# Gated linear recurrence over time with residual add, conditioned initial state

A Trainium2 kernel in raw Bass, and a series of changes to it. Each change is traced through the code, then its result is given.

The kernel treats 128 batch rows as 32 groups of four, 512 tokens per group, and every engine runs its own program: a prologue, a loop of seven trips over four groups, and a tail. Sync loads x into four `x_tile` slots and stores results from them; tensor transposes x and the weights, projects high and low halves into `logit_bank[h % 2][kind]`, and transposes hidden states back. Scalar computes sigmoids, logarithms and exponentials, gpsimd adds the two gates, and vector forms low halves, normalises, scans over time and adds x. Almost all ordering comes from semaphores that count 128-wide chunks, with thresholds `quarters(it, k, more)` equal to 16*it + 4*k + more. While one group is projected, the recurrence of the group before it runs and x of the group after it is transposed.

## The reference

~~~python
import numpy as np
import jax
import jax.numpy as jnp
def _softmax(x, axis=-1):
    return jax.nn.softmax(x, axis=axis)
def _gelu(x):
    return jax.nn.gelu(x, approximate=True)
def _silu(x):
    return jax.nn.silu(x)
def _sigmoid(x):
    return jax.nn.sigmoid(x)
def _layernorm(x, axis=-1, eps=1e-05):
    m = jnp.mean(x, axis=axis, keepdims=True)
    v = jnp.var(x, axis=axis, keepdims=True)
    return (x - m) / jnp.sqrt(v + eps)
def _scatter_add(tgt, idx, src, axis=0):
    return tgt.at[idx].add(src)
def _segment_sum(src, seg, n):
    return jax.ops.segment_sum(src, seg, n)
kernel_name = 'mk_cond_resid_d1_seqx_r2_372cbf'
def setup_inputs(seed: int=0):
    np.random.seed(seed)
    _w = jnp.asarray
    def _rec_inputs():
        import jax
        import jax.numpy as jnp
        _rk = jax.random.key(seed)
        x = -0.0003929 + 0.9999 * jax.random.normal(jax.random.fold_in(_rk, 1), (128, 128, 512), jnp.float32)
        _lenS = 128 - jax.random.randint(jax.random.fold_in(_rk, 7), (128,), 0, max(1, 128 // 4) + 1, jnp.int32)
        _lenS2 = 128 - jax.random.randint(jax.random.fold_in(_rk, 8), (128,), 0, max(1, 128 // 4) + 1, jnp.int32)
        cond_1024 = 0.00782532 + 1.00527 * jax.random.normal(jax.random.fold_in(_rk, 11), (128, 512), jnp.float32)
        return (x, cond_1024)
    x, cond_1024 = _rec_inputs()
    def _L0_cond_setup():
        import jax, jax.numpy as jnp
        import numpy as np
        EPS = 1e-08
        key = jax.random.key(seed)
        ks = jax.random.split(key, 8)
        B, S, D, H = (8, 1024, 512, 512)
        scale = 1.0 / np.sqrt(D)
        return {'input_seq': jax.random.normal(ks[0], (B, S, D), dtype=jnp.float32), 'initial_hidden': jax.random.normal(ks[1], (B, H), dtype=jnp.float32), 'W_f': jax.random.normal(ks[2], (H, D), dtype=jnp.float32) * scale, 'b_f': jnp.zeros((H,), dtype=jnp.float32), 'W_i': jax.random.normal(ks[3], (H, D), dtype=jnp.float32) * scale, 'b_i': jnp.zeros((H,), dtype=jnp.float32), 'W_h': jax.random.normal(ks[4], (H, D), dtype=jnp.float32) * scale, 'b_h': jnp.zeros((H,), dtype=jnp.float32)}
    _L0_cond_all = _L0_cond_setup()
    _L0_cond_in = {k: v for k, v in _L0_cond_all.items() if k in ('W_f', 'b_f', 'W_i', 'b_i', 'W_h', 'b_h')}
    del _L0_cond_all
    return {'x': x, 'cond_1024': cond_1024, 'L0_cond_W_f': _L0_cond_in['W_f'], 'L0_cond_b_f': _L0_cond_in['b_f'], 'L0_cond_W_i': _L0_cond_in['W_i'], 'L0_cond_b_i': _L0_cond_in['b_i'], 'L0_cond_W_h': _L0_cond_in['W_h'], 'L0_cond_b_h': _L0_cond_in['b_h']}
def reference(x, cond_1024, L0_cond_W_f, L0_cond_b_f, L0_cond_W_i, L0_cond_b_i, L0_cond_W_h, L0_cond_b_h):
    import jax
    import jax.numpy as jnp
    def _L0_cond_ref(input_seq, initial_hidden, W_f, b_f, W_i, b_i, W_h, b_h):
        import jax, jax.numpy as jnp
        import numpy as np
        EPS = 1e-08
        forget_gate = jax.nn.sigmoid(jnp.einsum('bsd,hd->bsh', input_seq, W_f) + b_f)
        input_gate = jax.nn.sigmoid(jnp.einsum('bsd,hd->bsh', input_seq, W_i) + b_i)
        gate_sum = forget_gate + input_gate + EPS
        forget_norm = forget_gate / gate_sum
        input_norm = input_gate / gate_sum
        candidate = jnp.einsum('bsd,hd->bsh', input_seq, W_h) + b_h
        new_info = input_norm * candidate
        log_ret = jnp.log(forget_norm + EPS)
        log_cumprod = jnp.cumsum(log_ret, axis=1)
        B, _, H = log_cumprod.shape
        padded = jnp.concatenate([jnp.zeros((B, 1, H), dtype=log_cumprod.dtype), log_cumprod], axis=1)
        scaling = jnp.exp(log_cumprod[:, -1:, :] - padded[:, :-1, :])
        hidden = jnp.cumsum(scaling * new_info, axis=1)
        hidden = hidden + jnp.exp(log_cumprod) * initial_hidden[:, None, :]
        return hidden
    x = x + _L0_cond_ref(x, cond_1024, L0_cond_W_f, L0_cond_b_f, L0_cond_W_i, L0_cond_b_i, L0_cond_W_h, L0_cond_b_h)
    return x
_drawn_inputs = setup_inputs
def setup_inputs(seed=0):
    import zlib
    import numpy as np
    out = dict(_drawn_inputs(seed))
    spreads = {'L0_cond_b_f': (0.0, 2.0), 'L0_cond_b_i': (0.0, 2.0), 'L0_cond_b_h': (0.0, 2.0)}
    factors = {'L0_cond_W_f': 3.734, 'L0_cond_W_i': 3.713}
    for name, (base, spread) in spreads.items():
        noise = np.random.default_rng([zlib.crc32(name.encode()), seed]).standard_normal(out[name].shape)
        drawn = base * np.exp(spread * noise) if base else spread * noise
        out[name] = jnp.asarray(drawn.astype(out[name].dtype))
    for name, factor in factors.items():
        out[name] = (out[name] * factor).astype(out[name].dtype)
    return out
~~~

## The kernel

This version passes the check below.

~~~python
from contextlib import ExitStack
import concourse.bass as bass
from concourse import mybir
P = 128
F32 = mybir.dt.float32
F32R = mybir.dt.float32r
ALU = mybir.AluOpType
ACT = mybir.ActivationFunctionType
BATCH, TIME, DIM = 128, 128, 512
HIDDEN = 512
GB = 4
GROUPS = BATCH // GB
TOK = GB * TIME
KC = DIM // P
HC = HIDDEN // P
PAD = TIME + 1
SLOTS = 4
EPS = 1e-8
FORGET, INPUT, CAND = range(3)
assert TIME == P and TOK == 512 and GROUPS % SLOTS == 0 and KC == HC == GB == 4
def build(nc, x, cond, w_f, b_f, w_i, b_i, w_h, b_h, out):
    ctx = ExitStack()
    with ctx:
        def sb(name, shape, dt=F32):
            return ctx.enter_context(nc.sbuf_tensor(name, shape, dt))
        def bank(name):
            return ctx.enter_context(nc.psum_tensor(name, [P, TOK], F32))
        def sem(name):
            return ctx.enter_context(nc.semaphore(name))
        x_tile = [sb(f"x_tile{s}", [P, GB, DIM]) for s in range(SLOTS)]
        xt_high = [sb(f"xt_high{s}", [P, KC, TOK], F32R) for s in range(2)]
        xt_low = [sb(f"xt_low{s}", [P, KC, TOK], F32R) for s in range(2)]
        wt_high = sb("wt_high", [P, 3, KC, HIDDEN], F32R)
        wt_low = sb("wt_low", [P, 3, KC, HIDDEN], F32R)
        forget = sb("forget", [P, HC, TOK])
        inp = sb("inp", [P, HC, TOK])
        norm = sb("norm", [P, HC, TOK])
        info = sb("info", [P, HC, TOK])
        log_ret = sb("log_ret", [P, HC, GB * PAD])
        cum_log = sb("cum_log", [P, HC, GB * PAD])
        decay = sb("decay", [P, HC, TOK])
        scaled = sb("scaled", [P, HC, TOK])
        keep_pad = sb("keep_pad", [P, GB * PAD])
        keep = sb("keep", [P, TOK])
        ident = sb("ident", [P, P])
        eps = sb("eps", [P, 1])
        cond_rows = sb("cond_rows", [BATCH, HIDDEN])
        cond_t = sb("cond_t", [P, HC, BATCH])
        cond_group = sb("cond_group", [P, HC, GB])
        bias_rows = sb("bias_rows", [3 * HC, P])
        bias = sb("bias", [P, 3 * HC])
        last_decay = x_tile[GROUPS % SLOTS]
        w_rows = [forget, inp, norm]
        logit_bank = [[bank(f"logits{s}_{k}") for k in range(3)] for s in range(2)]
        xt_bank = bank("xt_bank")
        ht_bank = bank("ht_bank")
        w_banks = [*logit_bank[1], ht_bank]
        first_banks = [xt_bank, *logit_bank[0]]
        last_banks = [ht_bank, *logit_bank[0]]
        x_loaded = [sem(f"x_loaded{s}") for s in range(SLOTS)]
        stored = [sem(f"stored{s}") for s in range(SLOTS)]
        last_stored = [sem(f"last_stored{b}") for b in range(GB)]
        w_loaded = [sem(f"w_loaded{h}") for h in range(HC)]
        small_loaded = [sem("bias_loaded"), sem("cond_loaded")]
        consts_zeroed = sem("consts_zeroed")
        ident_ready = sem("ident_ready")
        consts_ready = sem("consts_ready")
        small_transposed = sem("small_transposed")
        small_ready = sem("small_ready")
        w_transposed = sem("w_transposed")
        w_high_ready = sem("w_high_ready")
        w_low_ready = sem("w_low_ready")
        xt_ready = sem("xt_ready")
        x_high_ready = sem("x_high_ready")
        x_low_ready = sem("x_low_ready")
        logits_ready = [sem(f"logits_ready{k}") for k in range(3)]
        forget_ready = sem("forget_ready")
        input_ready = sem("input_ready")
        gate_sum_ready = sem("gate_sum_ready")
        cand_gated = sem("cand_gated")
        log_sum_ready = sem("log_sum_ready")
        recip_ready = sem("recip_ready")
        forget_normed = sem("forget_normed")
        info_ready = sem("info_ready")
        log_ret_ready = sem("log_ret_ready")
        cum_log_ready = sem("cum_log_ready")
        scaling_ready = sem("scaling_ready")
        cond_group_ready = sem("cond_group_ready")
        info_scaled = sem("info_scaled")
        info_summed = sem("info_summed")
        hidden_ready = sem("hidden_ready")
        ht_ready = sem("ht_ready")
        out_ready = sem("out_ready")
        def quarters(it, k, more=0):
            return it * (4 * SLOTS) + (4 * k + more)
        def decay_of(last_group):
            return last_decay if last_group else decay
        def seg(t, h):
            return t[:, h, :].rearrange("p (b s) -> p b s", s=PAD)
        block = ctx.enter_context(nc.Block())
        @block.sync
        def _(sp):
            def load(it, k):
                s = k % SLOTS
                first = it * (SLOTS * GB) + k * GB
                sp.dma_start(
                    x_tile[s][:, :, :], x[bass.ds(first, GB), :, :].rearrange("b s d -> s b d")
                ).then_inc(x_loaded[s], 16)
            def store(it, k):
                s = k % SLOTS
                first = it * (SLOTS * GB) + k * GB
                sp.wait_ge(out_ready, quarters(it, k, 4))
                sp.dma_start(
                    out[bass.ds(first, GB), :, :].rearrange("b s d -> s b d"), x_tile[s][:, :, :]
                ).then_inc(stored[s], 16)
            def store_last(it, k):
                for b in range(GB):
                    sp.wait_ge(out_ready, quarters(it, k, b + 1))
                    sp.dma_start(
                        out[GB * (it * SLOTS + k) + b, :, :], x_tile[k % SLOTS][:, b, :]
                    ).then_inc(last_stored[b], 16)
            def period(it, k, more):
                store(it, k - 1)
                if more:
                    sp.wait_ge(stored[(k - 1) % SLOTS], it * 16 + 16 * ((k - 1) // SLOTS + 1))
                    load(it, k + SLOTS - 1)
            def load_weights(h):
                for rows, w in zip(w_rows, (w_f, w_i, w_h)):
                    sp.dma_start(
                        rows[:, h, :], w[h * P : (h + 1) * P, :]
                    ).then_inc(w_loaded[h], 16)
            load_weights(0)
            load(0, 0)
            for k, b in enumerate((b_f, b_i, b_h)):
                sp.dma_start(
                    bias_rows[k * HC : (k + 1) * HC, :], b.rearrange("(c p) -> c p", p=P)
                ).then_inc(small_loaded[0], 16)
            for h in range(1, HC):
                load_weights(h)
            sp.dma_start(cond_rows[:, :], cond).then_inc(small_loaded[1], 16)
            for k in range(1, SLOTS):
                load(0, k)
            with sp.Fori(0, GROUPS // SLOTS - 1) as it:
                for k in range(1, SLOTS + 1):
                    period(it, k, True)
            for k in range(1, SLOTS):
                period(GROUPS // SLOTS - 1, k, False)
            store_last(GROUPS // SLOTS - 1, SLOTS - 1)
            for s in range(SLOTS):
                sp.wait_ge(stored[s], 16 * (GROUPS // SLOTS - (s == SLOTS - 1)))
            for b in range(GB):
                sp.wait_ge(last_stored[b], 16)
        @block.gpsimd
        def _(pool):
            nc.gpsimd.memset(ident[:, :], 0.0).then_inc(consts_zeroed, 1)
            pool.wait_ge(consts_zeroed, 1)
            nc.gpsimd.affine_select(
                out=ident[:, :], in_=ident[:, :], compare_op=ALU.not_equal, fill=1.0,
                base=0, pattern=[[-1, P]], channel_multiplier=1,
            ).then_inc(ident_ready, 1)
            def sum_gates(it, k, h, first=False):
                pool.wait_ge(input_ready, quarters(it, k, h + 1))
                if not first:
                    pool.wait_ge(info_ready, quarters(it, k, h - 3))
                nc.gpsimd.tensor_tensor(
                    norm[:, h, :], forget[:, h, :], inp[:, h, :], ALU.add
                ).then_inc(gate_sum_ready, 1)
            def take_cond(it, k, first=False):
                if first:
                    pool.wait_ge(small_ready, 2)
                else:
                    pool.wait_ge(hidden_ready, quarters(it, k))
                nc.gpsimd.tensor_copy(
                    cond_group[:, :, :], cond_t[:, :, bass.ds(it * (SLOTS * GB) + k * GB, GB)]
                ).then_inc(cond_group_ready, 1)
            def period(it, k, first=False):
                sum_gates(it, k, 0, first)
                sum_gates(it, k, 1, first)
                take_cond(it, k, first)
                sum_gates(it, k, 2, first)
                sum_gates(it, k, 3, first)
            period(0, 0, first=True)
            with pool.Fori(0, GROUPS // SLOTS - 1) as it:
                for k in range(1, SLOTS + 1):
                    period(it, k)
            for k in range(1, SLOTS):
                period(GROUPS // SLOTS - 1, k)
        @block.scalar
        def _(act):
            def split_high(it, k, c, source=xt_bank):
                act.wait_ge(xt_ready, quarters(it, k, c + 1))
                nc.scalar.copy(xt_high[k % 2][:, c, :], source[:, :]).then_inc(x_high_ready, 1)
            def recurrence(it, k, split, chunks=range(HC), last_group=False):
                decay = decay_of(last_group)
                nc.scalar.preload_act_table_set("natural_log_exp_and_others")
                for h in chunks:
                    act.wait_ge(gate_sum_ready, quarters(it, k, h + 1))
                    nc.scalar.activation(
                        norm[:, h, :], norm[:, h, :], ACT.Ln, bias=eps[:, 0:1]
                    ).then_inc(log_sum_ready, 1)
                for h in chunks:
                    act.wait_ge(log_sum_ready, quarters(it, k, h + 1))
                    nc.scalar.activation(
                        norm[:, h, :], norm[:, h, :], ACT.Exp, scale=-1.0
                    ).then_inc(recip_ready, 1)
                if split:
                    split_high(it, k + 2, 0)
                for h in chunks:
                    act.wait_ge(forget_normed, quarters(it, k, h + 1))
                    nc.scalar.activation(
                        seg(log_ret, h)[:, :, 1:PAD],
                        forget[:, h, :].rearrange("p (b s) -> p b s", s=TIME),
                        ACT.Ln, bias=eps[:, 0:1],
                    ).then_inc(log_ret_ready, 1)
                if last_group:
                    act.wait_ge(hidden_ready, quarters(it, k))
                    act.wait_ge(stored[GROUPS % SLOTS], 16 * (GROUPS // SLOTS))
                else:
                    act.wait_ge(ht_ready, quarters(it, k))
                for h in chunks:
                    act.wait_ge(cum_log_ready, quarters(it, k, h + 1))
                    cum = seg(cum_log, h)
                    nc.scalar.activation(
                        decay[:, h, :].rearrange("p (b s) -> p b s", s=TIME), cum[:, :, 1:PAD], ACT.Exp
                    )
                    for b in range(GB):
                        last = nc.scalar.activation(
                            scaled[:, h, b * TIME : (b + 1) * TIME], cum[:, b, 0:TIME],
                            ACT.Exp, bias=cum[:, b, TIME:PAD], scale=-1.0,
                        )
                    last.then_inc(scaling_ready, 1)
                if split:
                    split_high(it, k + 2, 1)
            def gates(it, k, split, chunks=range(HC)):
                nc.scalar.preload_act_table_set("sigmoid_and_others")
                for h in chunks:
                    for kind, gate, ready in ((FORGET, forget, forget_ready), (INPUT, inp, input_ready)):
                        act.wait_ge(logits_ready[kind], quarters(it, k, h + 1))
                        nc.scalar.activation(
                            gate[:, h, :], logit_bank[h % 2][kind][:, :], ACT.Sigmoid,
                            bias=bias[:, kind * HC + h : kind * HC + h + 1],
                        ).then_inc(ready, 1)
                    if split and h in (1, 2):
                        split_high(it, k + 1, h + 1)
            def weights_high(h):
                for kind in range(3):
                    n = 3 * h + kind
                    act.wait_ge(w_transposed, n + 1)
                    nc.scalar.copy(
                        wt_high[:, kind, :, h * P : (h + 1) * P],
                        w_banks[n % len(w_banks)][:, :].rearrange("p (c u) -> p c u", u=P),
                    ).then_inc(w_high_ready, 1)
            weights_high(0)
            for c in range(KC):
                split_high(0, 0, c, first_banks[c])
            weights_high(1)
            act.wait_ge(small_transposed, 1)
            nc.scalar.copy(bias[:, :], logit_bank[0][CAND][:, 0 : 3 * HC]).then_inc(small_ready, 1)
            weights_high(2)
            weights_high(3)
            act.wait_ge(small_transposed, 2)
            nc.scalar.copy(cond_t[:, :, :], xt_bank[:, :]).then_inc(small_ready, 1)
            for c in range(2):
                split_high(0, 1, c)
            act.wait_ge(small_ready, 1)
            act.wait_ge(consts_ready, 4)
            act.wait_ge(w_transposed, 3 * HC)
            gates(0, 0, True)
            with act.Fori(0, GROUPS // SLOTS - 1) as it:
                for k in range(1, SLOTS + 1):
                    recurrence(it, k - 1, True)
                    gates(it, k, True)
            last_it = GROUPS // SLOTS - 1
            for k in range(1, SLOTS - 1):
                recurrence(last_it, k - 1, True)
                gates(last_it, k, True)
            recurrence(last_it, SLOTS - 2, False)
            for chunks in ((0, 1), (2, 3)):
                gates(last_it, SLOTS - 1, False, chunks)
                recurrence(last_it, SLOTS - 1, False, chunks, last_group=True)
        @block.vector
        def _(dve):
            def split_low(it, k, c, source=xt_bank):
                dve.wait_ge(x_high_ready, quarters(it, k, c + 1))
                nc.vector.tensor_tensor(
                    xt_low[k % 2][:, c, :], source[:, :], xt_high[k % 2][:, c, :].bitcast(F32),
                    ALU.subtract,
                ).then_inc(x_low_ready, 1)
            def gate_candidate(it, k, h):
                dve.wait_ge(input_ready, quarters(it, k, h + 1))
                dve.wait_ge(logits_ready[CAND], quarters(it, k, h + 1))
                nc.vector.scalar_tensor_tensor(
                    info[:, h, :], logit_bank[h % 2][CAND][:, :],
                    bias[:, CAND * HC + h : CAND * HC + h + 1], inp[:, h, :], ALU.add, ALU.mult,
                ).then_inc(cand_gated, 1)
            def norm_forget(it, k, h):
                dve.wait_ge(recip_ready, quarters(it, k, h + 1))
                nc.vector.tensor_tensor(
                    forget[:, h, :], forget[:, h, :], norm[:, h, :], ALU.mult
                ).then_inc(forget_normed, 1)
            def norm_info(it, k, h):
                dve.wait_ge(cand_gated, quarters(it, k, h + 1))
                nc.vector.tensor_tensor(
                    info[:, h, :], info[:, h, :], norm[:, h, :], ALU.mult
                ).then_inc(info_ready, 1)
            def sum_logs(it, k, h):
                dve.wait_ge(log_ret_ready, quarters(it, k, h + 1))
                nc.vector.tensor_tensor_scan(
                    cum_log[:, h, :], keep_pad[:, :], log_ret[:, h, :], 0.0, ALU.mult, ALU.add
                ).then_inc(cum_log_ready, 1)
            def scale_info(it, k, h):
                dve.wait_ge(scaling_ready, quarters(it, k, h + 1))
                dve.wait_ge(info_ready, quarters(it, k, h + 1))
                nc.vector.tensor_tensor(
                    info[:, h, :], info[:, h, :], scaled[:, h, :], ALU.mult
                ).then_inc(info_scaled, 1)
            def sum_info(it, k, h):
                dve.wait_ge(info_scaled, quarters(it, k, h + 1))
                nc.vector.tensor_tensor_scan(
                    scaled[:, h, :], keep[:, :], info[:, h, :], 0.0, ALU.mult, ALU.add
                ).then_inc(info_summed, 1)
            def add_initial(it, k, h, last_group=False):
                decay = decay_of(last_group)
                dve.wait_ge(info_summed, quarters(it, k, h + 1))
                for b in range(GB):
                    t = slice(b * TIME, (b + 1) * TIME)
                    last = nc.vector.scalar_tensor_tensor(
                        decay[:, h, t], decay[:, h, t], cond_group[:, h, b : b + 1],
                        scaled[:, h, t], ALU.mult, ALU.add,
                    )
                last.then_inc(hidden_ready, 1)
            def add_x(it, k, b, source=ht_bank):
                dve.wait_ge(ht_ready, quarters(it, k, b + 1))
                nc.vector.tensor_tensor(
                    x_tile[k % SLOTS][:, b, :], source[:, :], x_tile[k % SLOTS][:, b, :], ALU.add
                ).then_inc(out_ready, 1)
            def period(it, k, split=True, last=False):
                for h in range(HC):
                    norm_forget(it, k - 1, h)
                if split:
                    split_low(it, k + 1, 0)
                for h in range(HC):
                    norm_info(it, k - 1, h)
                    sum_logs(it, k - 1, h)
                dve.wait_ge(cond_group_ready, it * SLOTS + k)
                scale_info(it, k - 1, 0)
                scale_info(it, k - 1, 1)
                sum_info(it, k - 1, 0)
                sum_info(it, k - 1, 1)
                add_initial(it, k - 1, 0)
                scale_info(it, k - 1, 2)
                add_initial(it, k - 1, 1)
                sum_info(it, k - 1, 2)
                scale_info(it, k - 1, 3)
                if split:
                    split_low(it, k + 1, 1)
                gate_candidate(it, k, 0)
                gate_candidate(it, k, 1)
                sum_info(it, k - 1, 3)
                add_initial(it, k - 1, 2)
                add_initial(it, k - 1, 3)
                if last:
                    half_recurrence(it, k, 0, (0, 1, 2, 3))
                    half_recurrence(it, k, 2, ())
                    return
                if split:
                    split_low(it, k + 1, 2)
                gate_candidate(it, k, 2)
                add_x(it, k - 1, 0)
                if split:
                    split_low(it, k + 1, 3)
                add_x(it, k - 1, 1)
                add_x(it, k - 1, 2)
                gate_candidate(it, k, 3)
                add_x(it, k - 1, 3)
            def half_recurrence(it, k, h, added):
                added = iter(added)
                def add_next():
                    for b in added:
                        add_x(it, k - 1, b)
                        return
                norm_forget(it, k, h)
                norm_forget(it, k, h + 1)
                for n in (h, h + 1):
                    if h:
                        gate_candidate(it, k, n)
                    sum_logs(it, k, n)
                for n in (h, h + 1):
                    norm_info(it, k, n)
                    add_next()
                dve.wait_ge(cond_group_ready, it * SLOTS + (k + 1))
                for n in (h, h + 1):
                    scale_info(it, k, n)
                    sum_info(it, k, n)
                    add_initial(it, k, n, last_group=True)
                    add_next()
            nc.vector.memset(keep_pad[:, :], 1.0).then_inc(consts_ready, 1)
            nc.vector.memset(keep[:, :], 1.0).then_inc(consts_ready, 1)
            nc.vector.memset(eps[:, :], EPS).then_inc(consts_ready, 1)
            nc.vector.memset(
                log_ret[:, :, :].rearrange("p h (b s) -> p (h b) s", s=PAD)[:, :, 0:1], 0.0
            ).then_inc(consts_ready, 1)
            dve.wait_ge(consts_ready, 2)
            nc.vector.memset(
                keep_pad[:, :].rearrange("p (b s) -> p b s", s=PAD)[:, :, 0:1], 0.0
            ).then_inc(consts_ready, 1)
            nc.vector.memset(
                keep[:, :].rearrange("p (b s) -> p b s", s=TIME)[:, :, 0:1], 0.0
            ).then_inc(consts_ready, 1)
            def weights_low(h):
                for kind in range(3):
                    n = 3 * h + kind
                    dve.wait_ge(w_high_ready, n + 1)
                    w = (slice(None), kind, slice(None), slice(h * P, (h + 1) * P))
                    nc.vector.tensor_tensor(
                        wt_low[w], w_banks[n % len(w_banks)][:, :].rearrange("p (c u) -> p c u", u=P),
                        wt_high[w].bitcast(F32), ALU.subtract,
                    ).then_inc(w_low_ready, 1)
            weights_low(0)
            for c in range(KC):
                split_low(0, 0, c, first_banks[c])
            for h in range(1, HC):
                weights_low(h)
            for c in range(2):
                split_low(0, 1, c)
            dve.wait_ge(consts_ready, 6)
            dve.wait_ge(small_ready, 1)
            gate_candidate(0, 0, 0)
            gate_candidate(0, 0, 1)
            split_low(0, 1, 2)
            gate_candidate(0, 0, 2)
            split_low(0, 1, 3)
            gate_candidate(0, 0, 3)
            with dve.Fori(0, GROUPS // SLOTS - 1) as it:
                for k in range(1, SLOTS + 1):
                    period(it, k)
            last_it = GROUPS // SLOTS - 1
            period(last_it, 1)
            period(last_it, 2)
            period(last_it, 3, split=False, last=True)
            for b in range(GB):
                add_x(last_it, SLOTS - 1, b, last_banks[b])
        @block.tensor
        def _(pe):
            def transpose_x(it, k, c, into=xt_bank):
                if c == 0:
                    pe.wait_ge(x_loaded[k % SLOTS], it * 16 + 16 * (k // SLOTS + 1))
                if k:
                    pe.wait_ge(x_low_ready, quarters(it, k, c))
                for b in range(GB):
                    last = nc.tensor.transpose(
                        into[:, b * TIME : (b + 1) * TIME],
                        x_tile[k % SLOTS][:, b, c * P : (c + 1) * P], ident[:, :],
                    )
                last.then_inc(xt_ready, 1)
            def transpose_hidden(it, k, b):
                if b == 0:
                    pe.wait_ge(hidden_ready, quarters(it, k, HC))
                if b:
                    pe.wait_ge(out_ready, quarters(it, k, b))
                for h in range(HC):
                    last = nc.tensor.transpose(
                        ht_bank[:, h * P : (h + 1) * P],
                        decay[:, h, b * TIME : (b + 1) * TIME], ident[:, :],
                    )
                last.then_inc(ht_ready, 1)
            def project(it, k, h, kind, first=False):
                if h == 0 and kind == FORGET:
                    pe.wait_ge(x_low_ready, quarters(it, k, KC))
                if first and h == 0:
                    pe.wait_ge(w_low_ready, kind + 1)
                if first and h == 1:
                    pe.wait_ge(w_low_ready, 3 * HC)
                if not first or h >= 2:
                    freed = (forget_ready, input_ready, cand_gated)[kind]
                    pe.wait_ge(freed, quarters(it, k, h - 1))
                high, low = xt_high[k % 2], xt_low[k % 2]
                units = slice(h * P, (h + 1) * P)
                for c in range(KC):
                    for n, (w, xt) in enumerate(((wt_high, high), (wt_high, low), (wt_low, high))):
                        last = nc.tensor.matmul(
                            logit_bank[h % 2][kind][:, :], w[:, kind, c, units], xt[:, c, :],
                            start=c == 0 and n == 0, stop=c == KC - 1 and n == 2,
                        )
                last.then_inc(logits_ready[kind], 1)
            def period(it, k, split=True):
                for h in range(HC):
                    project(it, k, h, FORGET)
                    if split:
                        transpose_x(it, k + 1, h)
                    if h == 3:
                        transpose_hidden(it, k - 1, 1)
                    project(it, k, h, INPUT)
                    if h == 3:
                        transpose_hidden(it, k - 1, 2)
                    project(it, k, h, CAND)
                    if h >= 2:
                        transpose_hidden(it, k - 1, 0 if h == 2 else 3)
            def transpose_weights(h):
                pe.wait_ge(w_loaded[h], 48)
                for kind in range(3):
                    n = 3 * h + kind
                    if n >= len(w_banks):
                        pe.wait_ge(w_low_ready, n - len(w_banks) + 1)
                    for c in range(KC):
                        last = nc.tensor.transpose(
                            w_banks[n % len(w_banks)][:, c * P : (c + 1) * P],
                            w_rows[kind][:, h, c * P : (c + 1) * P], ident[:, :],
                        )
                    last.then_inc(w_transposed, 1)
            pe.wait_ge(ident_ready, 1)
            transpose_weights(0)
            for c in range(KC):
                transpose_x(0, 0, c, first_banks[c])
            transpose_weights(1)
            pe.wait_ge(x_low_ready, KC)
            pe.wait_ge(small_loaded[0], 48)
            nc.tensor.transpose(
                logit_bank[0][CAND][:, 0 : 3 * HC], bias_rows[:, :], ident[0 : 3 * HC, 0 : 3 * HC]
            ).then_inc(small_transposed, 1)
            project(0, 0, 0, FORGET, first=True)
            transpose_weights(2)
            project(0, 0, 0, INPUT, first=True)
            transpose_weights(3)
            pe.wait_ge(small_loaded[1], 16)
            for h in range(HC):
                last = nc.tensor.transpose(
                    xt_bank[:, h * BATCH : (h + 1) * BATCH],
                    cond_rows[:, h * P : (h + 1) * P], ident[:, :],
                )
            last.then_inc(small_transposed, 1)
            pe.wait_ge(small_ready, 1)
            project(0, 0, 0, CAND, first=True)
            pe.wait_ge(small_ready, 2)
            transpose_x(0, 1, 0)
            for h in range(1, HC):
                project(0, 0, h, FORGET, first=True)
                transpose_x(0, 1, h)
                project(0, 0, h, INPUT, first=True)
                project(0, 0, h, CAND, first=True)
            with pe.Fori(0, GROUPS // SLOTS - 1) as it:
                for k in range(1, SLOTS + 1):
                    period(it, k)
            last_it = GROUPS // SLOTS - 1
            period(last_it, 1)
            period(last_it, 2)
            k = SLOTS - 1
            for h in range(2):
                for kind in (FORGET, INPUT, CAND):
                    project(last_it, k, h, kind)
            for h in range(2, HC):
                project(last_it, k, h, FORGET)
                transpose_hidden(last_it, k - 1, 2 * h - 4)
                project(last_it, k, h, INPUT)
                transpose_hidden(last_it, k - 1, 2 * h - 3)
            for h in range(2, HC):
                project(last_it, k, h, CAND)
            pe.wait_ge(cand_gated, quarters(last_it, k, HC))
            pe.wait_ge(out_ready, quarters(last_it, k))
            for h in range(HC):
                if h >= HC - 2:
                    pe.wait_ge(hidden_ready, quarters(last_it, k, h + 1))
                elif h == 0:
                    pe.wait_ge(hidden_ready, quarters(last_it, k, HC - 2))
                for b in range(GB):
                    last = nc.tensor.transpose(
                        last_banks[b][:, h * P : (h + 1) * P],
                        last_decay[:, h, b * TIME : (b + 1) * TIME], ident[:, :],
                    )
                    if h == HC - 1:
                        last.then_inc(ht_ready, 1)
_INS = ["x", "cond_1024", "L0_cond_W_f", "L0_cond_b_f", "L0_cond_W_i", "L0_cond_b_i", "L0_cond_W_h", "L0_cond_b_h"]
def kernel(**inputs):
    import numpy as _np
    import concourse.bacc as _bacc
    from concourse import mybir as _mybir
    from concourse.bass_utils import run_bass_kernel_spmd as _run
    nc = _bacc.Bacc("TRN2", target_bir_lowering=False, num_devices=1)
    arrays, args = {}, []
    for name in _INS:
        a = _np.ascontiguousarray(inputs[name])
        arrays[f"in_{name}_dram"] = a
        args.append(nc.dram_tensor(f"in_{name}_dram", a.shape, _mybir.dt.from_np(a.dtype), kind="ExternalInput").ap())
    args.append(nc.dram_tensor("out_0_dram", (BATCH, TIME, DIM), F32, kind="ExternalOutput").ap())
    build(nc, *args)
    r = _run(nc, [arrays], core_ids=[0])
    return r.results[0]["out_0_dram"]
~~~

## The check

Each version is built for the chip and then run in the instruction-level simulator with its race detector on. The run must end, and the outputs must be finite and agree with the reference within bounds. A version can fail by a data race (a PSUM bank conflict among them), a semaphore race, a deadlock, NaN or inf, wrong values, a read of memory that it has not written, or a refusal by the build. The simulator fills memory that was never written with NaN and refuses most reads of bytes that still belong to an earlier tile.

## Change 1, to the kernel above

~~~diff
--- before.py
+++ after.py
@@ -229,8 +229,8 @@
                             ACT.Exp, bias=cum[:, b, TIME:PAD], scale=-1.0,
                         )
                     last.then_inc(scaling_ready, 1)
-                if split:
-                    split_high(it, k + 2, 1)
+                    if split and h == 1:
+                        split_high(it, k + 2, 1)
             def gates(it, k, split, chunks=range(HC)):
                 nc.scalar.preload_act_table_set("sigmoid_and_others")
                 for h in chunks:
@@ -345,6 +345,8 @@
                 dve.wait_ge(cond_group_ready, it * SLOTS + k)
                 scale_info(it, k - 1, 0)
                 scale_info(it, k - 1, 1)
+                if split:
+                    split_low(it, k + 1, 1)
                 sum_info(it, k - 1, 0)
                 sum_info(it, k - 1, 1)
                 add_initial(it, k - 1, 0)
@@ -352,13 +354,11 @@
                 add_initial(it, k - 1, 1)
                 sum_info(it, k - 1, 2)
                 scale_info(it, k - 1, 3)
-                if split:
-                    split_low(it, k + 1, 1)
                 gate_candidate(it, k, 0)
-                gate_candidate(it, k, 1)
                 sum_info(it, k - 1, 3)
                 add_initial(it, k - 1, 2)
                 add_initial(it, k - 1, 3)
+                gate_candidate(it, k, 1)
                 if last:
                     half_recurrence(it, k, 0, (0, 1, 2, 3))
                     half_recurrence(it, k, 2, ())
@@ -366,9 +366,9 @@
                 if split:
                     split_low(it, k + 1, 2)
                 gate_candidate(it, k, 2)
-                add_x(it, k - 1, 0)
                 if split:
                     split_low(it, k + 1, 3)
+                add_x(it, k - 1, 0)
                 add_x(it, k - 1, 1)
                 add_x(it, k - 1, 2)
                 gate_candidate(it, k, 3)
@@ -464,14 +464,14 @@
                         decay[:, h, b * TIME : (b + 1) * TIME], ident[:, :],
                     )
                 last.then_inc(ht_ready, 1)
-            def project(it, k, h, kind, first=False):
+            def project(it, k, h, kind, first=False, part=(0, 1, 2, 3)):
                 if h == 0 and kind == FORGET:
                     pe.wait_ge(x_low_ready, quarters(it, k, KC))
                 if first and h == 0:
                     pe.wait_ge(w_low_ready, kind + 1)
                 if first and h == 1:
                     pe.wait_ge(w_low_ready, 3 * HC)
-                if not first or h >= 2:
+                if part[0] == 0 and (not first or h >= 2):
                     freed = (forget_ready, input_ready, cand_gated)[kind]
                     pe.wait_ge(freed, quarters(it, k, h - 1))
                 high, low = xt_high[k % 2], xt_low[k % 2]
@@ -482,20 +482,26 @@
                             logit_bank[h % 2][kind][:, :], w[:, kind, c, units], xt[:, c, :],
                             start=c == 0 and n == 0, stop=c == KC - 1 and n == 2,
                         )
-                last.then_inc(logits_ready[kind], 1)
+                if part[-1] == KC - 1:
+                    last.then_inc(logits_ready[kind], 1)
             def period(it, k, split=True):
                 for h in range(HC):
                     project(it, k, h, FORGET)
-                    if split:
+                    if split and h != 1:
                         transpose_x(it, k + 1, h)
                     if h == 3:
-                        transpose_hidden(it, k - 1, 1)
+                        transpose_hidden(it, k - 1, 0)
                     project(it, k, h, INPUT)
                     if h == 3:
+                        transpose_hidden(it, k - 1, 1)
+                        project(it, k, h, CAND, part=(0, 1))
                         transpose_hidden(it, k - 1, 2)
-                    project(it, k, h, CAND)
-                    if h >= 2:
-                        transpose_hidden(it, k - 1, 0 if h == 2 else 3)
+                        project(it, k, h, CAND, part=(2, 3))
+                        transpose_hidden(it, k - 1, 3)
+                    else:
+                        project(it, k, h, CAND)
+                    if split and h == 0:
+                        transpose_x(it, k + 1, 1)
             def transpose_weights(h):
                 pe.wait_ge(w_loaded[h], 48)
                 for kind in range(3):
~~~

The change gives `project` a `part` argument, splits the last CAND projection of each tensor `period` around a `transpose_hidden`, and reorders x splits, transposes and vector steps. Two things are to be checked: whether `logit_bank[1][CAND]` holds every chunk product exactly once when `logits_ready[CAND]` rises, and whether `transpose_hidden`, `split_low` and `add_x` wait on each other through `out_ready` and `x_low_ready` without a cycle.

The loop in `project` still reads `for c in range(KC):`, so each partial CAND call issues all twelve matmuls into `logit_bank[1][CAND]`. `part` steers only two lines: the call with `(0, 1)` takes the `cand_gated` wait, and the call with `(2, 3)` makes the increment. The second call sets `start` again at `c == 0 and n == 0`. The Trainium skill's "PSUM — Partial Sum Buffer" says such a matmul clears the bank's written bits and overwrites; the other eleven then add. `gate_candidate(it, k, 3)` needs `logits_ready[CAND]` at 16*it+4*k+4, which only the second call supplies, so it reads every product once.

Tensor issues `transpose_x(it, k + 1, 3)` before `transpose_hidden(it, k - 1, 0)`. Vector's `split_low(it, k + 1, 3)` therefore needs no `out_ready` count of group k-1, and `add_x(it, k - 1, 0)` follows it. Hidden transpose b then waits for b sums, and sum b waits for transpose b. The CAND wait of chunk 3, 4*k+2, comes from `gate_candidate(it, k, 1)`, issued earlier. `transpose_x(it, k + 1, 1)` waits for `split_low` of chunk 0 and stands behind the CAND projection of chunk 0, whose `cand_gated` 4*k-1 the previous group gave. No circle closes.

Verdict: it passes the check.

Result: the version passed the check.

## Change 2, to the kernel above

~~~diff
--- before.py
+++ after.py
@@ -275,7 +275,7 @@
                 recurrence(last_it, k - 1, True)
                 gates(last_it, k, True)
             recurrence(last_it, SLOTS - 2, False)
-            for chunks in ((0, 1), (2, 3)):
+            for chunks in ((0, 1), (2,), (3,)):
                 gates(last_it, SLOTS - 1, False, chunks)
                 recurrence(last_it, SLOTS - 1, False, chunks, last_group=True)
         @block.vector
@@ -360,8 +360,18 @@
                 add_initial(it, k - 1, 2)
                 add_initial(it, k - 1, 3)
                 if last:
-                    half_recurrence(it, k, 0, (0, 1, 2, 3))
-                    half_recurrence(it, k, 2, ())
+                    last_norms(it, k, (0, 1))
+                    add_x(it, k - 1, 0)
+                    last_sums(it, k, (0, 1))
+                    add_x(it, k - 1, 1)
+                    gate_candidate(it, k, 2)
+                    last_initials(it, k, (0, 1))
+                    add_x(it, k - 1, 2)
+                    last_norms(it, k, (2,))
+                    last_sums(it, k, (2,))
+                    last_initials(it, k, (2,))
+                    gate_candidate(it, k, 3)
+                    add_x(it, k - 1, 3)
                     return
                 if split:
                     split_low(it, k + 1, 2)
@@ -373,27 +383,21 @@
                 add_x(it, k - 1, 2)
                 gate_candidate(it, k, 3)
                 add_x(it, k - 1, 3)
-            def half_recurrence(it, k, h, added):
-                added = iter(added)
-                def add_next():
-                    for b in added:
-                        add_x(it, k - 1, b)
-                        return
-                norm_forget(it, k, h)
-                norm_forget(it, k, h + 1)
-                for n in (h, h + 1):
-                    if h:
-                        gate_candidate(it, k, n)
-                    sum_logs(it, k, n)
-                for n in (h, h + 1):
-                    norm_info(it, k, n)
-                    add_next()
+            def last_norms(it, k, chunks):
+                for h in chunks:
+                    norm_forget(it, k, h)
+                for h in chunks:
+                    norm_info(it, k, h)
+                    sum_logs(it, k, h)
+            def last_sums(it, k, chunks):
+                for h in chunks:
+                    scale_info(it, k, h)
+                for h in chunks:
+                    sum_info(it, k, h)
+            def last_initials(it, k, chunks):
                 dve.wait_ge(cond_group_ready, it * SLOTS + (k + 1))
-                for n in (h, h + 1):
-                    scale_info(it, k, n)
-                    sum_info(it, k, n)
-                    add_initial(it, k, n, last_group=True)
-                    add_next()
+                for h in chunks:
+                    add_initial(it, k, h, last_group=True)
             nc.vector.memset(keep_pad[:, :], 1.0).then_inc(consts_ready, 1)
             nc.vector.memset(keep[:, :], 1.0).then_inc(consts_ready, 1)
             nc.vector.memset(eps[:, :], EPS).then_inc(consts_ready, 1)
@@ -438,6 +442,9 @@
             period(last_it, 1)
             period(last_it, 2)
             period(last_it, 3, split=False, last=True)
+            last_norms(last_it, SLOTS - 1, (3,))
+            last_sums(last_it, SLOTS - 1, (3,))
+            last_initials(last_it, SLOTS - 1, (3,))
             for b in range(GB):
                 add_x(last_it, SLOTS - 1, b, last_banks[b])
         @block.tensor
@@ -453,14 +460,16 @@
                         x_tile[k % SLOTS][:, b, c * P : (c + 1) * P], ident[:, :],
                     )
                 last.then_inc(xt_ready, 1)
-            def transpose_hidden(it, k, b):
+            def transpose_hidden(it, k, b, last_group=False):
+                decay = decay_of(last_group)
+                into = last_banks[b] if last_group else ht_bank
                 if b == 0:
                     pe.wait_ge(hidden_ready, quarters(it, k, HC))
-                if b:
+                if b and not last_group:
                     pe.wait_ge(out_ready, quarters(it, k, b))
                 for h in range(HC):
                     last = nc.tensor.transpose(
-                        ht_bank[:, h * P : (h + 1) * P],
+                        into[:, h * P : (h + 1) * P],
                         decay[:, h, b * TIME : (b + 1) * TIME], ident[:, :],
                     )
                 last.then_inc(ht_ready, 1)
@@ -542,33 +551,10 @@
                 for k in range(1, SLOTS + 1):
                     period(it, k)
             last_it = GROUPS // SLOTS - 1
-            period(last_it, 1)
-            period(last_it, 2)
-            k = SLOTS - 1
-            for h in range(2):
-                for kind in (FORGET, INPUT, CAND):
-                    project(last_it, k, h, kind)
-            for h in range(2, HC):
-                project(last_it, k, h, FORGET)
-                transpose_hidden(last_it, k - 1, 2 * h - 4)
-                project(last_it, k, h, INPUT)
-                transpose_hidden(last_it, k - 1, 2 * h - 3)
-            for h in range(2, HC):
-                project(last_it, k, h, CAND)
-            pe.wait_ge(cand_gated, quarters(last_it, k, HC))
-            pe.wait_ge(out_ready, quarters(last_it, k))
-            for h in range(HC):
-                if h >= HC - 2:
-                    pe.wait_ge(hidden_ready, quarters(last_it, k, h + 1))
-                elif h == 0:
-                    pe.wait_ge(hidden_ready, quarters(last_it, k, HC - 2))
-                for b in range(GB):
-                    last = nc.tensor.transpose(
-                        last_banks[b][:, h * P : (h + 1) * P],
-                        last_decay[:, h, b * TIME : (b + 1) * TIME], ident[:, :],
-                    )
-                    if h == HC - 1:
-                        last.then_inc(ht_ready, 1)
+            for k in range(1, SLOTS):
+                period(last_it, k, split=k < SLOTS - 1)
+            for b in range(GB):
+                transpose_hidden(last_it, SLOTS - 1, b, last_group=True)
 _INS = ["x", "cond_1024", "L0_cond_W_f", "L0_cond_b_f", "L0_cond_W_i", "L0_cond_b_i", "L0_cond_W_h", "L0_cond_b_h"]
 def kernel(**inputs):
     import numpy as _np
~~~

The change runs the final group's last two hidden chunks one at a time, replaces `half_recurrence` with three helpers, and lets `period` and `transpose_hidden` serve the tensor tail. Two things are to be checked: whether the new scalar, vector and tensor orders leave every wait of the last group reachable, and whether `hidden_ready` alone shows that all `last_banks` have been read before `transpose_hidden` overwrites them.

With `last_it` 7, group 3's counts start at 124. Scalar takes chunks 0 and 1, then 2, then 3. `last_norms(it, k, (0, 1))` raises `forget_normed` to 126 before any scaling wait of that group; chunk 2 raises 127 before `scale_info` needs `scaling_ready` 127, and chunk 3 follows alike. On tensor, `period` needs `out_ready` 121 before the INPUT projection of chunk 3 and 122 before its CAND projection. `add_x` 0 and 1 supply both before `gate_candidate(it, k, 2)`. Hidden transpose 3 needs 123, from `add_x` 2. All waits are reachable.

The first final transpose waits for `hidden_ready` 128, from `add_initial` of chunk 3. `ht_bank` is last read by `add_x(it, k - 1, 3)` and `logit_bank[0][CAND]` by `gate_candidate(it, k, 2)`; both precede it on vector, a strict FIFO queue by the Trainium skill's "PSUM — Partial Sum Buffer". The FORGET and INPUT banks are last read by scalar's chunk 2 sigmoids. Scalar's queue is FIFO too, and its later `scaling_ready` 128 precedes that `add_initial`. The four targets are distinct banks, so no further wait is needed.

Verdict: it passes the check.

Result: the version passed the check.

## Change 3, to the kernel above

~~~diff
--- before.py
+++ after.py
@@ -229,8 +229,8 @@
                             ACT.Exp, bias=cum[:, b, TIME:PAD], scale=-1.0,
                         )
                     last.then_inc(scaling_ready, 1)
-                if split:
-                    split_high(it, k + 2, 1)
+                    if split and h == 1:
+                        split_high(it, k + 2, 1)
             def gates(it, k, split, chunks=range(HC)):
                 nc.scalar.preload_act_table_set("sigmoid_and_others")
                 for h in chunks:
@@ -345,6 +345,8 @@
                 dve.wait_ge(cond_group_ready, it * SLOTS + k)
                 scale_info(it, k - 1, 0)
                 scale_info(it, k - 1, 1)
+                if split:
+                    split_low(it, k + 1, 1)
                 sum_info(it, k - 1, 0)
                 sum_info(it, k - 1, 1)
                 add_initial(it, k - 1, 0)
@@ -352,13 +354,11 @@
                 add_initial(it, k - 1, 1)
                 sum_info(it, k - 1, 2)
                 scale_info(it, k - 1, 3)
-                if split:
-                    split_low(it, k + 1, 1)
                 gate_candidate(it, k, 0)
-                gate_candidate(it, k, 1)
                 sum_info(it, k - 1, 3)
                 add_initial(it, k - 1, 2)
                 add_initial(it, k - 1, 3)
+                gate_candidate(it, k, 1)
                 if last:
                     half_recurrence(it, k, 0, (0, 1, 2, 3))
                     half_recurrence(it, k, 2, ())
@@ -366,9 +366,9 @@
                 if split:
                     split_low(it, k + 1, 2)
                 gate_candidate(it, k, 2)
-                add_x(it, k - 1, 0)
                 if split:
                     split_low(it, k + 1, 3)
+                add_x(it, k - 1, 0)
                 add_x(it, k - 1, 1)
                 add_x(it, k - 1, 2)
                 gate_candidate(it, k, 3)
@@ -464,19 +464,19 @@
                         decay[:, h, b * TIME : (b + 1) * TIME], ident[:, :],
                     )
                 last.then_inc(ht_ready, 1)
-            def project(it, k, h, kind, first=False):
+            def project(it, k, h, kind, first=False, part=(0, 1, 2, 3)):
                 if h == 0 and kind == FORGET:
                     pe.wait_ge(x_low_ready, quarters(it, k, KC))
                 if first and h == 0:
                     pe.wait_ge(w_low_ready, kind + 1)
                 if first and h == 1:
                     pe.wait_ge(w_low_ready, 3 * HC)
-                if not first or h >= 2:
+                if part[0] == 0 and (not first or h >= 2):
                     freed = (forget_ready, input_ready, cand_gated)[kind]
                     pe.wait_ge(freed, quarters(it, k, h - 1))
                 high, low = xt_high[k % 2], xt_low[k % 2]
                 units = slice(h * P, (h + 1) * P)
-                for c in range(KC):
+                for c in part:
                     for n, (w, xt) in enumerate(((wt_high, high), (wt_high, low), (wt_low, high))):
                         last = nc.tensor.matmul(
                             logit_bank[h % 2][kind][:, :], w[:, kind, c, units], xt[:, c, :],
~~~

The change adds a `part` argument that `project` loops over, which no call passes, and moves the scalar and vector splits of x, `gate_candidate` and `add_x`. Two things are to be checked: whether the moved `split_high` and `split_low` meet the unchanged tensor order without a cycle of waits, and whether `project` with its default `part` keeps its matmuls, `cand_gated` wait and `logits_ready` increment.

Tensor still issues `transpose_x(it, k + 1, 1)` after the FORGET projection of chunk 1. That projection needs `forget_ready` at 4*k, which the previous group's sigmoids gave, and the transpose needs `split_low` of chunk 0, which vector issues before its logs are summed. Scalar's `split_high` after scaling chunk 1 can thus complete, and vector's moved `split_low` of chunk 1 after it. `gate_candidate(it, k, 1)` still precedes the CAND projection of chunk 3, which needs `cand_gated` 4*k+2.

`split_low` of chunk 3 now precedes `add_x(it, k - 1, 0)`. Its source, `transpose_x(it, k + 1, 3)`, follows hidden transpose 0 on tensor, and that one waits only for `hidden_ready`. Hidden transpose 1, the first to need `out_ready`, comes after `transpose_x` of chunk 3. The order closes no circle.

With the default `part`, `part[0] == 0` is true, so the bank wait reduces to `not first or h >= 2`. `for c in part:` visits 0 to 3: twelve matmuls, one `start`, one `stop`. The line `last.then_inc(logits_ready[kind], 1)` remains unconditional.

Verdict: it passes the check.

Result: the version passed the check.

## Change 4, on top of change 1

~~~diff
--- before.py
+++ after.py
@@ -471,12 +471,12 @@
                     pe.wait_ge(w_low_ready, kind + 1)
                 if first and h == 1:
                     pe.wait_ge(w_low_ready, 3 * HC)
-                if part[0] == 0 and (not first or h >= 2):
+                if not first or h >= 2:
                     freed = (forget_ready, input_ready, cand_gated)[kind]
                     pe.wait_ge(freed, quarters(it, k, h - 1))
                 high, low = xt_high[k % 2], xt_low[k % 2]
                 units = slice(h * P, (h + 1) * P)
-                for c in range(KC):
+                for c in part:
                     for n, (w, xt) in enumerate(((wt_high, high), (wt_high, low), (wt_low, high))):
                         last = nc.tensor.matmul(
                             logit_bank[h % 2][kind][:, :], w[:, kind, c, units], xt[:, c, :],
~~~

The change makes `project` loop over `part` alone and wait on the freed bank's semaphore in both partial calls. Two things are to be checked: whether the two partial CAND calls form one accumulation in `logit_bank[1][CAND]` with a single `start`, and whether the second call's `cand_gated` threshold is reached without that call's own `logits_ready` increment.

With `for c in part:`, the call with `(0, 1)` issues six matmuls and the call with `(2, 3)` the other six. `start=c == 0 and n == 0` is true only for the first matmul of the first call; `stop` is true only at c 3, n 2. Between the calls `transpose_hidden(it, k - 1, 2)` writes `ht_bank`. The Trainium skill's "PSUM — Partial Sum Buffer" confines the clearing of written bits to the 2 KiB bank that is written, and each `bank(name)` is 512 float32 columns, a bank of its own. The bits in `logit_bank[1][CAND]` survive, and the second six add to the first six.

The bank wait now stands in both calls, each time `cand_gated` at 16*it+4*k+2. That count comes from `gate_candidate(it, k, 1)`, which vector issues before `split_low(it, k + 1, 2)` and which reads logits of chunk 1. The first call has already met it, and the count never falls. The `logits_ready` increment of chunk 3 feeds only `gate_candidate(it, k, 3)`, which would give 4*k+4, so the second wait passes at once.

Verdict: it passes the check.

Result: the version passed the check.

## Change 5, on top of change 4

~~~diff
--- before.py
+++ after.py
@@ -229,8 +229,8 @@
                             ACT.Exp, bias=cum[:, b, TIME:PAD], scale=-1.0,
                         )
                     last.then_inc(scaling_ready, 1)
-                    if split and h == 1:
-                        split_high(it, k + 2, 1)
+                if split:
+                    split_high(it, k + 2, 1)
             def gates(it, k, split, chunks=range(HC)):
                 nc.scalar.preload_act_table_set("sigmoid_and_others")
                 for h in chunks:
@@ -471,7 +471,7 @@
                     pe.wait_ge(w_low_ready, kind + 1)
                 if first and h == 1:
                     pe.wait_ge(w_low_ready, 3 * HC)
-                if not first or h >= 2:
+                if part[0] == 0 and (not first or h >= 2):
                     freed = (forget_ready, input_ready, cand_gated)[kind]
                     pe.wait_ge(freed, quarters(it, k, h - 1))
                 high, low = xt_high[k % 2], xt_low[k % 2]
~~~

The change moves scalar's `split_high` of chunk 1 behind the whole scaling loop and limits `project`'s bank wait to calls whose `part` begins at 0. Two things are to be checked: whether scalar can finish scaling chunks 2 and 3 while vector waits in `split_low` for `x_high_ready`, and whether the first partial CAND call's `cand_gated` wait also covers the second call's writes.

Scalar's scaling loop waits, per chunk, only for `cum_log_ready`. Vector issues all four `sum_logs(it, k - 1, h)` before the `cond_group_ready` wait and the two `scale_info` calls, hence before `split_low(it, k + 1, 1)`. While vector stands in that call, scalar can write `scaled` for chunks 2 and 3 and reach `split_high`. That needs `transpose_x(it, k + 1, 1)`, which tensor issues after the CAND projection of chunk 0. The transpose needs `split_low` of chunk 0, already issued; the projection needs `cand_gated` at 4*k-1, from the previous group's chunk 2. Scalar therefore raises `x_high_ready` to 4*(k+1)+2 and vector goes on.

The call with `part=(0, 1)` waits for `cand_gated` at 4*k+2, so `gate_candidate(it, k, 1)` has finished reading `logit_bank[1][CAND]`. The call with `part=(2, 3)` follows on the same engine. The bank's next reader, `gate_candidate(it, k, 3)`, waits for `logits_ready[CAND]` at 4*k+4, and only the second call raises that. No reader can stand between the calls, so one wait covers both.

Verdict: it passes the check.

Result: the version passed the check.

## Change 6, on top of change 1

~~~diff
--- before.py
+++ after.py
@@ -476,7 +476,7 @@
                     pe.wait_ge(freed, quarters(it, k, h - 1))
                 high, low = xt_high[k % 2], xt_low[k % 2]
                 units = slice(h * P, (h + 1) * P)
-                for c in range(KC):
+                for c in part:
                     for n, (w, xt) in enumerate(((wt_high, high), (wt_high, low), (wt_low, high))):
                         last = nc.tensor.matmul(
                             logit_bank[h % 2][kind][:, :], w[:, kind, c, units], xt[:, c, :],
~~~

The change makes `project` issue only the contraction chunks named in `part` instead of all of them in every call. Two things are to be checked: whether the two partial CAND calls together accumulate all four chunks in `logit_bank[1][CAND]` across the `transpose_hidden` between them, and whether the one `cand_gated` wait and one `logits_ready` increment cover both calls.

`for c in part:` gives the first CAND call chunks 0 and 1 and the second call chunks 2 and 3, three matmuls per chunk, twelve in all. `start` is true only at c 0, n 0, so the second call begins without clearing anything. The `transpose_hidden(it, k - 1, 2)` between them writes `ht_bank`. `logit_bank[1][CAND]` is another tensor of [P, 512] float32 values, a full 2 KiB bank, and a matrix write clears written bits only in its own bank. Chunks 2 and 3 therefore add onto the sums of chunks 0 and 1.

The call with `part[0] == 0` waits for `cand_gated` at 16*it+4*k+2, which `gate_candidate(it, k, 1)` gives after the last read of that bank. Vector issues it before `split_low(it, k + 1, 2)`, without any need of chunk 3's logits. Only `part[-1] == KC - 1` lets the increment happen, on the twelfth matmul, and matmuls complete in program order. `gate_candidate(it, k, 3)` waits for 4*k+4, so it starts with all twelve products present.

Verdict: it passes the check.

Result: the version passed the check.

## Change 7, on top of change 2

~~~diff
--- before.py
+++ after.py
@@ -275,7 +275,7 @@
                 recurrence(last_it, k - 1, True)
                 gates(last_it, k, True)
             recurrence(last_it, SLOTS - 2, False)
-            for chunks in ((0, 1), (2,), (3,)):
+            for chunks in ((0, 1), (2, 3)):
                 gates(last_it, SLOTS - 1, False, chunks)
                 recurrence(last_it, SLOTS - 1, False, chunks, last_group=True)
         @block.vector
~~~

The change makes scalar process the final group's hidden chunks 2 and 3 together, while vector keeps handling them one after the other. Two things are to be checked: whether vector can raise `forget_normed` for chunk 3 before it needs `scaling_ready` for chunk 2, and whether `gates` for chunk 3 can obtain its logits before `recurrence` of chunk 2 starts.

Scalar now calls `recurrence` with chunks 2 and 3 together, and each of its loops runs over both before the next loop begins. With `last_it` 7, group 3 counts from 124. In the loop over `forget_normed`, chunk 2 needs 127 and chunk 3 needs 128; only after that loop does the scaling loop raise `scaling_ready` to 127. On vector, `last_norms(it, k, (2,))` raises `forget_normed` to 127, and `last_sums(it, k, (2,))` then waits in `scale_info` for `scaling_ready` 127. `norm_forget` of chunk 3 stands behind it, in `last_norms(last_it, SLOTS - 1, (3,))`. So vector waits for scalar's scaling of chunk 2, and scalar waits for vector's norm of chunk 3, with the counts stuck at 126 and 127.

The logits are no obstacle. The chunk 3 FORGET and INPUT projections need `forget_ready` and `input_ready` 126 and `out_ready` 121, all given earlier, so `gates` finishes both chunks.

With vector stopped, `add_x(it, k - 1, 3)` never lifts `out_ready` to 124 for sync's store, and tensor's final transposes never see `hidden_ready` 128.

Verdict: it deadlocks.

Result: the version deadlocked.

~~~text
DeadlockException: Deadlock detected!
simulate(): machine quiescent with 38 timeline(s) still parked — deadlock:
  core 0 I-1025: parked on SemWait { wait: SyncWait { sync_type: semaphore, id: 138, ant_name: Some("forget_normed"), wait_mode: sem_ge_imm, wait_value: Some(128), wait_reg: None }, receive_overhead_ns: 8 }
  core 0 I-1028: parked on DeviceAcquire { device: Engine { engine: Activation, component: WAIT_STAGE }, role: OTHER, parts: DeviceParts { mask: 65535, mode: 0 } }
  core 0 I-148: parked on SemWait { wait: SyncWait { sync_type: semaphore, id: 148, ant_name: Some("out_ready"), wait_mode: sem_ge_imm, wait_value: Some(124), wait_reg: None }, receive_overhead_ns: 0 }
[cut]
~~~

## Change 8, on top of change 4

~~~diff
--- before.py
+++ after.py
@@ -476,7 +476,7 @@
                     pe.wait_ge(freed, quarters(it, k, h - 1))
                 high, low = xt_high[k % 2], xt_low[k % 2]
                 units = slice(h * P, (h + 1) * P)
-                for c in part:
+                for c in range(KC):
                     for n, (w, xt) in enumerate(((wt_high, high), (wt_high, low), (wt_low, high))):
                         last = nc.tensor.matmul(
                             logit_bank[h % 2][kind][:, :], w[:, kind, c, units], xt[:, c, :],
~~~

The change makes `project` issue all contraction chunks in every call, whatever `part` names. Two things are to be checked: whether the second partial CAND call's `start` leaves each product counted once in `logit_bank[1][CAND]` when `logits_ready[CAND]` rises, and whether no engine reads that bank between the two calls.

Both CAND calls at `h == 3` now run `for c in range(KC):`, twelve matmuls each into `logit_bank[1][CAND]`. `start=c == 0 and n == 0` holds for the first matmul of each call. In the second call that matmul covers all 128 partitions and 512 columns, clears the bank's written bits and overwrites, so the first call's sums are dropped. The remaining eleven matmuls add to it, and each product stands once. The increment hangs on the last matmul of the `(2, 3)` call, because of the two only that one has `part[-1] == KC - 1`; matmuls complete in program order.

Between the calls tensor writes `ht_bank` in `transpose_hidden(it, k - 1, 2)`. In the loop, of the logit banks scalar reads only FORGET and INPUT, and `logit_bank[1][CAND]` is read only by `gate_candidate` of odd chunks. Chunk 1's read is finished at `cand_gated` 16*it+4*k+2, the count for which both calls wait and which vector gives before chunk 3's logits matter. Chunk 3's read needs `logits_ready[CAND]` at 4*k+4, raised after the second call. The interval has no reader.

Verdict: it passes the check.

Result: the version passed the check.
